# A change to a kernel

A Trainium2 kernel in raw Bass. Each change is traced through the code before it is run; then its result is given, and at the end why.

## The inputs

The reference program's inputs, by name, type and shape:

~~~text
x: float32 [8, 512, 512]
ctx_2048: float32 [8, 77, 1024]
mask_S_fk1: float32 [512]
mask_S_fk0: float32 [512]
L0_xattn_Wq: float32 [512, 1024]
L0_xattn_Wk: float32 [1024, 1024]
L0_xattn_Wv: float32 [1024, 1024]
L0_xattn_Wo: float32 [1024, 512]
L0_xattn_bo: float32 [512]
L0_xattn_token_indices_A: int32 [2]
L0_xattn_token_indices_B: int32 [2]
L1_xattn_wq: float32 [512, 512]
L1_xattn_wk: float32 [1024, 128]
L1_xattn_wv: float32 [1024, 128]
L1_xattn_wo: float32 [512, 512]
L1_xattn_norm_w: float32 [512]
L2_xattn_Wq: float32 [512, 1024]
L2_xattn_Wk: float32 [1024, 1024]
L2_xattn_Wv: float32 [1024, 1024]
L2_xattn_Wo: float32 [1024, 512]
L2_xattn_bo: float32 [512]
L2_xattn_token_indices_A: int32 [2]
L2_xattn_token_indices_B: int32 [2]
L3_xattn_wq: float32 [512, 512]
L3_xattn_wk: float32 [1024, 128]
L3_xattn_wv: float32 [1024, 128]
L3_xattn_wo: float32 [512, 512]
L3_xattn_norm_w: float32 [512]
~~~

## The kernel

This version passes the check below. Parts that the changes do not touch are left out, as marked.

~~~python
from contextlib import ExitStack
import concourse.bass as bass
from concourse import mybir
F32 = mybir.dt.float32
F32R = mybir.dt.float32r
I32 = mybir.dt.int32
ALU = mybir.AluOpType
ACT = mybir.ActivationFunctionType
AX_X = mybir.AxisListType.X
P = 128
B, TOK, D = 8, 512, 512
CTX, CW = 77, 1024
ROWS = B * CTX
KC = CW // P
XC = D // P
PAIRS = 2
GROUPS, GH = 4, 4
TILES = TOK // P
SC = GH * CTX
CH = -(-SC // 3)
CHUNK_ROWS = [min(CH, SC - CH * n) for n in range(3)]
PART = 2048
BLK = 256
HALF = ROWS // 2
SUPPRESS, EPS = 20.0, 1e-5
UNITS2 = 2 * GROUPS
VROWS = [min(P, ROWS - P * r) for r in range(-(-ROWS // P))]
class Kind:
    def __init__(self, name, heads_wide, kv_blocks, pieces, out_chunks):
        self.name = name
        self.Q = heads_wide
        self.blocks = kv_blocks
        self.pieces = pieces
        self.O = out_chunks
        self.DH = 128 * heads_wide // GH
        self.key_dmas = 2 if name == "A" else GH
        queries, acc = [], []
        for u in range(B * GROUPS):
            queries += [("q", u, m) for m in range(self.Q)]
            if name == "B" and u % GROUPS == 0:
                queries.append(("stats", u // GROUPS))
            acc += [("pv", u, m) for m in range(self.Q)]
            if u % GROUPS == GROUPS - 1:
                acc += [("proj", u // GROUPS, m) for m in range(XC)]
        self.at = {item: n for order in (queries, acc) for n, item in enumerate(order)}
        self.queries2, self.acc2 = len(queries) // (B // 2), len(acc) // (B // 2)
# ... lines 47 to 57 left out
KIND_A = Kind("A", 2, *value_pieces(64, 2), 8)
KIND_B = Kind("B", 1, *value_pieces(32, 1), 4)
def three_passes(pe, out, weights, moving, start, stop):
    pe.matmul(out, weights[0], moving[0], start=start, stop=False)
    pe.matmul(out, weights[0], moving[1], start=False, stop=False)
    return pe.matmul(out, weights[1], moving[0], start=False, stop=stop)
def wait_apart(eng, semaphore, value, seen):
    eng.wait_ge(semaphore, value)
    eng.sem_inc(seen, 1)
def context_block(nc, ctxT, kvw, k_scr, v_scr, k1_scr, v1_scr, x_in, stream):
    NJ = PAIRS * GROUPS
    with ExitStack() as ctx:
        def sb(name, shape, dt):
            return ctx.enter_context(nc.sbuf_tensor(name, shape, dt))
        def sem(name):
            return ctx.enter_context(nc.semaphore(name))
        ctx_raw = sb("ctx_raw", [P, KC, ROWS], F32)
        ctx_s = sb("ctx_s", [P, 2, KC, ROWS], F32R)
        w_raw = sb("kvw_raw", [P, 2, KC, BLK], F32)
        w_s = sb("kvw_s", [P, 2, 2, KC, BLK], F32R)
        k_out = sb("k_out", [P, 2, 2, ROWS], F32R)
        v_out = sb("v_out", [P, len(VROWS), 2, BLK], F32R)
        banks = [ctx.enter_context(nc.psum_tensor(f"ctx_bank{i}", [P, 512], F32)) for i in range(8)]
        ctx_loaded, w_loaded = sem("ctx_loaded"), [sem("kw_loaded"), sem("vw_loaded")]
        ctx_hi, ctx_lo = sem("ctx_hi"), sem("ctx_lo")
        w_hi, w_lo = [sem("kw_hi"), sem("vw_hi")], [sem("kw_lo"), sem("vw_lo")]
        k_mm, v_mm = sem("k_mm"), sem("v_mm")
        k_hi, k_lo, v_hi, v_lo = sem("k_hi"), sem("k_lo"), sem("v_hi"), sem("v_lo")
        k_stored, v_stored, x_copied = sem("k_stored"), sem("v_stored"), sem("x_copied")
        sp_seen = sem("ctx_sp_seen")
        NV = len(VROWS)
        FULL = sum(r == P for r in VROWS)
        block = ctx.enter_context(nc.Block())
        @block.sync
        def _(sp):
            for counted in (k_lo, v_lo, k_stored, v_stored):
                sp.sem_inc(counted, 1)
            sp.dma_start(ctx_raw[:, :, :], ctxT).then_inc(ctx_loaded, 16)
            for slot in range(2):
                sp.dma_start(w_raw[:, slot], kvw[slot]).then_inc(w_loaded[slot], 16)
            sp.dma_start(stream, x_in).then_inc(x_copied, 16)
            with sp.Fori(0, NJ) as j:
                for slot in range(2):
                    wait_apart(sp, w_hi[slot], j + 1, sp_seen)
                    wait_apart(sp, w_lo[slot], j + 1, sp_seen)
                    sp.dma_start(w_raw[:, slot], kvw[2 * j + 2 + slot]).then_inc(w_loaded[slot], 16)
                for m in range(2):
                    wait_apart(sp, k_lo, 4 * j + 2 * m + 3, sp_seen)
                    for h in range(2):
                        sp.dma_start(k_scr[j, :, :, m, h].rearrange("b q n -> q b n"),
                                     k_out[:, m, h].bitcast(F32).rearrange("q (b n) -> q b n", b=B))\
                          .then_inc(k_stored, 16)
                wait_apart(sp, v_lo, NV * j + NV + 1, sp_seen)
                sp.dma_start(v_scr[j, 0:FULL * P].rearrange("(r p) s n -> p r s n", p=P),
                             v_out[:, 0:FULL].bitcast(F32)).then_inc(v_stored, 16)
                sp.dma_start(v_scr[j, FULL * P:ROWS], v_out[0:VROWS[-1], FULL].bitcast(F32)).then_inc(v_stored, 16)
            for p in range(PAIRS):
                sp.wait_ge(k_lo, 4 * NJ + 2 * p + 3)
                for h in range(2):
                    sp.dma_start(k1_scr[p, :, :, h].rearrange("b q n -> q b n"),
                                 k_out[:, p, h].bitcast(F32).rearrange("q (b n) -> q b n", b=B))\
                      .then_inc(k_stored, 16)
                sp.wait_ge(v_lo, NV * (NJ + p + 1) + 1)
                for h in range(2):
                    sp.dma_start(v1_scr[p, 0:FULL * P, h].rearrange("(r p) n -> p r n", p=P),
                                 v_out[:, 0:FULL, h, 0:P].bitcast(F32)).then_inc(v_stored, 16)
                sp.dma_start(v1_scr[p, FULL * P:ROWS],
                             v_out[0:VROWS[-1], FULL, :, 0:P].bitcast(F32)).then_inc(v_stored, 16)
            sp.wait_ge(k_stored, 64 * NJ + 32 * PAIRS + 1)
            sp.wait_ge(v_stored, 32 * NJ + 48 * PAIRS + 1)
            sp.wait_ge(x_copied, 16)
        @block.scalar
        def _(act):
            def split_weights(slot, j):
                act.wait_ge(w_loaded[slot], 16 * j + 16)
                if slot == 0:
                    act.wait_ge(k_mm, 4 * j)
                else:
                    act.wait_ge(v_mm, NV * j)
                act.activation(w_s[:, slot, 0], w_raw[:, slot], ACT.Copy).then_inc(w_hi[slot], 1)
            def drain_keys(n, j, stored):
                m, h = n // 2, n % 2
                act.wait_ge(k_mm, 4 * j + n + 1)
                if n == 0:
                    act.wait_ge(k_stored, stored + 1)
                act.activation(k_out[:, m, 0, h * HALF:(h + 1) * HALF], banks[n][:, 0:HALF], ACT.Copy)\
                   .then_inc(k_hi, 1)
            def drain_values(r, item, width, stored):
                act.wait_ge(v_mm, item + 1)
                if r == 0:
                    act.wait_ge(v_stored, stored + 1)
                act.activation(v_out[0:VROWS[r], r, 0, 0:width], banks[4 + r % 4][0:VROWS[r], 0:width], ACT.Copy)\
                   .then_inc(v_hi, 1)
            act.wait_ge(ctx_loaded, 16)
            for k in range(KC):
                act.activation(ctx_s[:, 0, k], ctx_raw[:, k], ACT.Copy).then_inc(ctx_hi, 1)
            split_weights(0, 0)
            split_weights(1, 0)
            with act.Fori(0, NJ) as j:
                for n in range(4):
                    drain_keys(n, j, 64 * j)
                split_weights(0, j + 1)
                for r in range(NV):
                    drain_values(r, NV * j + r, BLK, 32 * j)
                split_weights(1, j + 1)
            for p in range(PAIRS):
                for h in range(2):
                    drain_keys(2 * p + h, NJ, 64 * NJ)
                for r in range(NV):
                    drain_values(r, NV * (NJ + p) + r, P, 32 * NJ + 48 * p)
        @block.vector
        def _(dve):
            def split_weights(slot, j):
                dve.wait_ge(w_hi[slot], j + 1)
                dve.tensor_tensor(w_s[:, slot, 1], w_raw[:, slot], w_s[:, slot, 0].bitcast(F32), ALU.subtract)\
                   .then_inc(w_lo[slot], 1)
            def drain_keys(n, j):
                m, h = n // 2, n % 2
                dve.wait_ge(k_hi, 4 * j + n + 1)
                dve.tensor_tensor(k_out[:, m, 1, h * HALF:(h + 1) * HALF], banks[n][:, 0:HALF],
                                  k_out[:, m, 0, h * HALF:(h + 1) * HALF].bitcast(F32), ALU.subtract)\
                   .then_inc(k_lo, 1)
            def drain_values(r, item, width):
                dve.wait_ge(v_hi, item + 1)
                dve.tensor_tensor(v_out[0:VROWS[r], r, 1, 0:width], banks[4 + r % 4][0:VROWS[r], 0:width],
                                  v_out[0:VROWS[r], r, 0, 0:width].bitcast(F32), ALU.subtract).then_inc(v_lo, 1)
            for k in range(KC):
                dve.wait_ge(ctx_hi, k + 1)
                dve.tensor_tensor(ctx_s[:, 1, k], ctx_raw[:, k], ctx_s[:, 0, k].bitcast(F32), ALU.subtract)\
                   .then_inc(ctx_lo, 1)
            split_weights(0, 0)
            split_weights(1, 0)
            with dve.Fori(0, NJ) as j:
                for n in range(4):
                    drain_keys(n, j)
                split_weights(0, j + 1)
                for r in range(NV):
                    drain_values(r, NV * j + r, BLK)
                split_weights(1, j + 1)
            for p in range(PAIRS):
                for h in range(2):
                    drain_keys(2 * p + h, NJ)
                for r in range(NV):
                    drain_values(r, NV * (NJ + p) + r, P)
        @block.tensor
        def _(pe):
            def keys(n, slot, col):
                h = n % 2
                for k in range(KC):
                    mm = three_passes(pe, banks[n][:, 0:HALF],
                                      [w_s[:, slot, s, k, col:col + P] for s in range(2)],
                                      [ctx_s[:, s, k, h * HALF:(h + 1) * HALF] for s in range(2)],
                                      k == 0, k == KC - 1)
                mm.then_inc(k_mm, 1)
            def values(r, slot, col, width):
                for k in range(KC):
                    mm = three_passes(pe, banks[4 + r % 4][0:VROWS[r], 0:width],
                                      [ctx_s[:, s, k, r * P:r * P + VROWS[r]] for s in range(2)],
                                      [w_s[:, slot, s, k, col:col + width] for s in range(2)],
                                      k == 0, k == KC - 1)
                mm.then_inc(v_mm, 1)
            pe.wait_ge(ctx_lo, KC)
            with pe.Fori(0, NJ) as j:
                pe.wait_ge(w_lo[0], j + 1)
                for n in range(4):
                    pe.wait_ge(k_lo, 4 * j + 1)
                    keys(n, 0, (n // 2) * P)
                pe.wait_ge(w_lo[1], j + 1)
                for r in range(NV):
                    pe.wait_ge(v_lo, NV * j + (2 if r == 4 else 1))
                    values(r, 1, 0, BLK)
            for p in range(PAIRS):
                pe.wait_ge(w_lo[p], NJ + 1)
                for h in range(2):
                    pe.wait_ge(k_lo, 4 * NJ + 1)
                    keys(2 * p + h, p, 0)
                for r in range(NV):
                    pe.wait_ge(v_lo, NV * (NJ + p) + (2 if r == 4 else 1))
                    values(r, p, P, P)
def attention_block(nc, stream, k_scr, v_scr, k1_scr, v1_scr, wqA, woA, wqB, woB, boA, normB, masks, tokens,
                    token_words):
    with ExitStack() as ctx:
        def sb(name, shape, dt):
            return ctx.enter_context(nc.sbuf_tensor(name, shape, dt))
        def sem(name):
            return ctx.enter_context(nc.semaphore(name))
# ... lines 244 to 246 left out
        prob = sb("prob", [P, 2, TILES, SC], F32)
        pT_s = sb("pT_s", [P, 3, 2, TOK], F32R)
        o_s = sb("o_s", [P, 2, 8, TOK], F32R)
        w_s = sb("w_s", [P, 4, 2, PART], F32R)
        stage = sb("stage", [P, PART], F32)
        xsq = sb("xsq", [P, XC, TOK], F32)
        keys_s = sb("keys_s", [P, 2, 2 * SC], F32R)
        vals_s = sb("vals_s", [P, 2, 4, 2, P], F32R)
        x_power = sb("x_power", [P, TOK], F32)
        ident = sb("ident", [P, P], F32)
        mean_w = sb("mean_w", [P, 1], F32)
        mhalf = sb("mhalf", [P, TILES], F32)
        mask_s = sb("mask_s", [P, TOK], F32R)
        hit_s = sb("hit_s", [P, PAIRS, SC], F32R)
        bo = sb("bo", [P, PAIRS, XC], F32)
        nw = sb("nw", [P, PAIRS, XC], F32)
        mx = sb("mx", [P, 2, 4 * GH], F32)
        sums = sb("sums", [P, 2, 4 * GH], F32)
        rinv = sb("rinv", [P, 2, 4 * GH], F32)
        ms = sb("ms", [P, 2, TILES], F32)
        rstd = sb("rstd", [P, 2, TILES], F32)
        hit_now = sb("hit_now", [P, SC], F32R)
        bo_now = sb("bo_now", [P, XC], F32)
        nw_now = sb("nw_now", [P, XC], F32)
        tok_i = sb("tok_i", [P, 8], I32)
        tok_f = sb("tok_f", [P, 2, 8], F32)
        mask_raw, mask_b = xsq[:, 0], xsq[:, 1]
        iota_t = xsq[:, 2, 0:CTX]
        cmp_t = [xsq[:, 2, CTX * (1 + n):CTX * (2 + n)] for n in range(4)]
        def bank(name):
            return ctx.enter_context(nc.psum_tensor(name, [P, 512], F32))
        q_bank = [bank("q_bank0"), bank("q_bank1")]
        s_bank = [bank("s_bank0"), bank("s_bank1")]
        t_bank = [bank("t_bank0"), bank("t_bank1")]
        acc_bank = [bank("acc_bank0"), bank("acc_bank1")]
        consts, cleared, setup_loaded = sem("consts"), sem("setup_cleared"), sem("setup_loaded")
        chain, setup_done, zeroed, picked = sem("dve_chain"), sem("setup_done"), sem("kv_zeroed"), sem("layer_picked")
        sp_seen, pool_seen = sem("sp_seen"), sem("pool_seen")
        class Sems:
            def __init__(self, k):
                self.all = []
                def named(name):
                    self.all.append(sem(f"{k}_{name}"))
                    return self.all[-1]
                self.x_loaded = [named(f"x_loaded{k}") for k in range(XC)]
                self.x_hi, self.x_sq, self.x_power = map(named, ("x_hi", "x_sq", "x_power"))
                self.x_lo = [named("x_lo_dve"), named("x_lo_pool")]
                self.keys_loaded = [named("keys_loaded0"), named("keys_loaded1")]
                self.vals_loaded = [named("vals_loaded0"), named("vals_loaded1")]
                self.q_mm, self.q_hi, self.q_out = map(named, ("q_mm", "q_hi", "q_out"))
                self.s_mm, self.s_max, self.s_sub = map(named, ("s_mm", "s_max", "s_sub"))
                self.p_exp, self.p_sum, self.p_inv, self.p_norm = map(named, ("p_exp", "p_sum", "p_inv", "p_norm"))
                self.t_mm, self.t_hi, self.t_lo = map(named, ("t_mm", "t_hi", "t_lo"))
                self.acc_mm, self.o_hi, self.acc_out = map(named, ("acc_mm", "o_hi", "acc_out"))
                self.rstd_ready = named("rstd_ready")
                self.stored = [named(f"stored{k}") for k in range(XC)]
        sems = {"A": Sems("A"), "B": Sems("B")}
        w_loaded, w_scaled, w_hi, w_lo = map(sem, ("w_loaded", "w_scaled", "w_hi", "w_lo"))
        AHEAD, PER_PAIR = 2, 6
        def weight_count(p, n):
            return PER_PAIR * p + (AHEAD + n + 2)
        def upto(J, per_unit, s, n):
            return J * (UNITS2 * per_unit) + (per_unit * s + n + 1)
        def acc_upto(kind, J, item):
            return J * kind.acc2 + (kind.at[item] + 2)
        def query_upto(kind, J, item):
            return J * kind.queries2 + (kind.at[item] + 2)
        SPLIT_ORDER = (0, 2, 1, 3)
        def x_lo_part(eng, S, J, b, k):
            eng.wait_ge(S.x_hi, 8 * J + (4 * b + SPLIT_ORDER.index(k) + 2))
            eng.tensor_tensor(x_s[:, 1, k], x[:, b % 2, k], x_s[:, 0, k].bitcast(F32), ALU.subtract)\
               .then_inc(S.x_lo[k // 2], 1)
        def layer_before(kind, p):
            return (sems["A"], KIND_A, 4 * p + 4) if kind.name == "B" else (sems["B"], KIND_B, 4 * p)
        def layer_after(kind, p):
            return (sems["B"], 4 * p) if kind.name == "A" else (sems["A"], 4 * p + 4)
        def pipeline(eng, p, first, step, weights=None):
# ... lines 324 to 328 left out
            with eng.Fori(0, B // 2 - 1) as it:
                J = 4 * p + it
# ... lines 331 to 336 left out
        SPLITS = {"A": {(False, 0): (0, 2), (False, 1): (1, 3), (True, 7): (2, 0)},
# ... lines 338 to 342 left out
        block = ctx.enter_context(nc.Block())
        @block.sync
        def _(sp):
            for S in sems.values():
                for counted in S.all:
                    sp.sem_inc(counted, 1)
            for counted in (w_loaded, w_scaled, w_hi, w_lo):
                sp.sem_inc(counted, 1)
            sp.wait_ge(cleared, 1)
            sp.dma_start(mask_raw[0:1], masks[0:1]).then_inc(setup_loaded, 16)
            sp.dma_start(mask_raw[32:33], masks[0:1]).then_inc(setup_loaded, 16)
            sp.dma_start(mask_raw[64:65], masks[1:2]).then_inc(setup_loaded, 16)
            sp.dma_start(mask_raw[96:97], masks[1:2]).then_inc(setup_loaded, 16)
            sp.dma_start(tok_i[:, :], tokens[:, ::token_words].partition_broadcast(P)).then_inc(setup_loaded, 16)
            sp.dma_start(bo[:, :, :], boA).then_inc(setup_loaded, 16)
            sp.dma_start(nw[:, :, :], normB).then_inc(setup_loaded, 16)
            def load_weights(src):
                sp.dma_start(stage[:, :], src).then_inc(w_loaded, 16)
            def load_x(S, b, slot, k):
                sp.dma_start(x[:, slot, k], stream[b][:, k]).then_inc(S.x_loaded[k], 16)
            def load_keys(kind, p, s, b):
                g, slot, loaded = s % GROUPS, s % 2, sems[kind.name].keys_loaded[s % 2]
# ... lines 365 to 389 left out
            def layer(kind, p):
                S = sems[kind.name]
# ... lines 392 to 428 left out
                with sp.Fori(0, B // 2 - 1) as it:
                    J = 4 * p + it
# ... lines 431 to 433 left out
                for s in range(2, UNITS2 + 2):
                    step(4 * p + last, s, last, True)
                    weights(True, s)
            for b in range(2):
                for k in range(XC):
                    if b == 1:
                        sp.wait_ge(sems["A"].x_loaded[k], 17)
                    load_x(sems["A"], b, b, k)
            sp.wait_ge(zeroed, 2)
            for s in range(2):
                load_keys(KIND_A, 0, s, 0)
                load_vals(KIND_A, 0, s, 0)
            for n, src in enumerate((wqA[0, 1], wqA[0, 0], woA[0, 0])):
                if n:
                    sp.wait_ge(w_lo, n + 1)
                load_weights(src)
            with sp.Fori(0, PAIRS) as p:
                layer(KIND_A, p)
                layer(KIND_B, p)
            sp.wait_ge(w_loaded, 16 * (AHEAD + 1 + PER_PAIR * PAIRS) + 1)
            for k in range(XC):
                sp.wait_ge(sems["A"].x_loaded[k], 16 * B * PAIRS + 33)
            for slot in range(2):
                sp.wait_ge(sems["A"].keys_loaded[slot], 16 * KIND_A.key_dmas * (B * GROUPS // 2 * PAIRS + 1) + 1)
                sp.wait_ge(sems["A"].vals_loaded[slot], 16 * len(KIND_A.pieces) * (B * GROUPS // 2 * PAIRS + 1) + 1)
        @block.tensor
        def _(pe):
            def layer(kind, p):
                S = sems[kind.name]
# ... lines 463 to 515 left out
                def values(J, s, m):
                    out = acc_free(J, ("pv", s, m))
                    if m == 0:
                        pe.wait_ge(S.vals_loaded[s % 2], (J * 4 + (s // 2 + 1)) * (16 * len(kind.pieces)) + 1)
                    mine = [i for i, (_, o) in enumerate(kind.blocks) if o == m]
                    for i in mine:
                        n = kind.blocks[i][0]
                        rows = CHUNK_ROWS[n]
                        pe.wait_ge(S.t_lo, upto(J, 3, s, n + 1))
                        mm = three_passes(pe, out[:, :], [vals_s[0:rows, s % 2, i, h] for h in range(2)],
                                          [pT_s[0:rows, n, h] for h in range(2)], i == mine[0], i == mine[-1])
                    mm.then_inc(S.acc_mm, 1)
# ... lines 528 to 592 left out
                    if not a and s % GROUPS == GROUPS - 1 and has_next:
                        stats(J, (s + 1) // GROUPS)
                pipeline(pe, p, first, step)
            pe.wait_ge(consts, 4)
            pe.wait_ge(setup_done, 1)
            with pe.Fori(0, PAIRS) as p:
                layer(KIND_A, p)
                layer(KIND_B, p)
        @block.scalar
        def _(act):
            def layer(kind, p):
                S = sems[kind.name]
# ... lines 605 to 692 left out
                pipeline(act, p, first, step, weights)
            def weights_hi(p, n, part, scaled=False):
                act.wait_ge(w_loaded, 16 * weight_count(p, n) - 15)
                if scaled:
                    act.wait_ge(w_scaled, p + 2)
                act.activation(w_s[:, part, 0], stage[:, :], ACT.Copy).then_inc(w_hi, 1)
            for k in SPLIT_ORDER:
                act.wait_ge(sems["A"].x_loaded[k], 17)
                act.activation(x_s[:, 0, k], x[:, 0, k], ACT.Copy).then_inc(sems["A"].x_hi, 1)
            for n, part in enumerate((1, 0)):
                weights_hi(0, n - AHEAD, part)
            with act.Fori(0, PAIRS) as p:
                layer(KIND_A, p)
                layer(KIND_B, p)
        @block.vector
        def _(dve):
            links = [0]
            def link(ins):
                links[0] += 1
                ins.then_inc(chain, 1)
                dve.wait_ge(chain, links[0])
            link(dve.memset(hit_s[:, :, :].bitcast(F32), 0.0))
            dve.wait_ge(consts, 5)
            dve.wait_ge(setup_loaded, 16 * 7)
            link(dve.tensor_scalar(mask_b, mask_raw, 1.0, SUPPRESS * float(KIND_A.DH) ** 0.5, ALU.subtract, ALU.mult))
            link(dve.tensor_copy(mask_s[:, :], mask_b))
            for row in (32, 96):
                link(dve.tensor_tensor(mask_s[row:row + 1, :], mask_b[row:row + 1], mask_s[row:row + 1, :].bitcast(F32),
                                       ALU.subtract))
            link(dve.tensor_copy(tok_f[:, 0, :], tok_i[:, :]))
            link(dve.tensor_scalar(tok_f[:, 1, :], tok_f[:, 0, :], float(CTX), None, ALU.add))
            for p in range(PAIRS):
                for which in range(2):
                    hits = [(w, 4 * p + 2 * which + i) for w in range(2) for i in range(2)]
                    for n, (w, i) in enumerate(hits):
                        if n == 0:
                            link(dve.tensor_scalar(cmp_t[which], iota_t, tok_f[:, w, i:i + 1], None, ALU.is_equal))
                        else:
                            link(dve.scalar_tensor_tensor(out=cmp_t[which], in0=iota_t, scalar=tok_f[:, w, i:i + 1],
                                                          in1=cmp_t[which], op0=ALU.is_equal, op1=ALU.max))
                link(dve.tensor_tensor(cmp_t[2], cmp_t[0], cmp_t[1], ALU.mult))
                link(dve.tensor_tensor(cmp_t[0], cmp_t[0], cmp_t[2], ALU.subtract))
                for row in (0, 32, 64, 96):
                    link(dve.tensor_copy(hit_s[row:row + 1, p].rearrange("q (h n) -> q h n", h=GH),
                                         cmp_t[row // 64][row:row + 1].unsqueeze(1).broadcast_to([1, GH, CTX])))
            dve.memset(bo_now[:, :], 0.0).then_inc(setup_done, 1)
            dve.wait_ge(setup_done, 1)
            def layer(kind, p):
                S = sems[kind.name]
                Q, a = kind.Q, kind.name == "A"
                def halves(J, s, half):
                    slot = s % 2
                    for t in (2 * half, 2 * half + 1):
                        dve.wait_ge(S.s_mm, upto(J, TILES, s, t + 1))
                        dve.tensor_reduce(mx[:, slot, GH * t:GH * t + GH],
                                          s_bank[t % 2][:, 0:SC].rearrange("q (h n) -> q h n", h=GH),
# ... lines 749 to 846 left out
                def weights(tail, s):
                    if (tail, s) in SPLITS[kind.name]:
                        n, part = SPLITS[kind.name][(tail, s)]
                        if n == 2:
                            dve.wait_ge(w_loaded, 16 * weight_count(p, n) - 15)
                            for k in range(XC):
                                sc = dve.tensor_scalar(stage[:, 512 * k:512 * k + 512], stage[:, 512 * k:512 * k + 512],
                                                       nw_now[:, k:k + 1], None, ALU.mult)
                            sc.then_inc(w_scaled, 1)
                        weights_lo(p, n, part)
                pipeline(dve, p, first, step, weights)
            def weights_lo(p, n, part):
                dve.wait_ge(w_hi, weight_count(p, n))
                dve.tensor_tensor(w_s[:, part, 1], stage[:, :], w_s[:, part, 0].bitcast(F32), ALU.subtract)\
                   .then_inc(w_lo, 1)
            for k in range(2):
                x_lo_part(dve, sems["A"], 0, 0, k)
            for n, part in enumerate((1, 0)):
                weights_lo(0, n - AHEAD, part)
            with dve.Fori(0, PAIRS) as p:
                layer(KIND_A, p)
                layer(KIND_B, p)
        @block.gpsimd
        def _(pool):
            pool.memset(xsq[:, :, :], 0.0).then_inc(cleared, 1)
            pool.memset(ident[:, :], 0.0).then_inc(consts, 1)
            pool.memset(mean_w[:, :], KIND_B.DH / D).then_inc(consts, 1)
            pool.memset(mhalf[:, :], -0.5).then_inc(consts, 1)
            pool.wait_ge(consts, 3)
            pool.wait_ge(cleared, 1)
            pool.affine_select(out=ident[:, :], in_=ident[:, :], compare_op=ALU.not_equal, fill=1.0, base=0,
                               pattern=[[-1, P]], channel_multiplier=1).then_inc(consts, 1)
            pool.iota(iota_t, [[1, CTX]], base=0, channel_multiplier=0,
                      allow_small_or_imprecise_dtypes=True).then_inc(consts, 1)
            def layer(kind, p):
                S = sems[kind.name]
                a = kind.name == "A"
                def x_lo(S, J, b):
                    for k in (2, 3):
                        x_lo_part(pool, S, J, b, k)
                def sum_squares(S, J, b):
                    if b >= 1:
                        pool.wait_ge(S.q_mm, query_upto(kind, J, ("stats", b - 1)))
                    for k in range(1, XC):
                        pool.wait_ge(S.x_sq, 8 * J + (4 * b + k + 2))
# ... lines 892 to 931 left out
                x_lo_part(pool, sems["A"], 0, 0, k)
# ... lines 933 to 935 left out
def build(nc, words):
    def dram(name, shape, dt=F32, kind="ExternalInput"):
        return nc.dram_tensor(name, shape, dt, kind=kind).ap()
    x_in = dram("x_in", (B, P, XC, TOK))
    ctxT = dram("ctxT", (P, KC, ROWS))
    kvw = dram("kvw", (2 * PAIRS * GROUPS + 2, P, KC, BLK))
    wqA, woA = dram("wqA", (PAIRS, 2, P, 2048)), dram("woA", (PAIRS, 2, P, 2048))
    wqB, woB = dram("wqB", (PAIRS, P, 2048)), dram("woB", (PAIRS, P, 2048))
    boA, normB = dram("boA", (P, PAIRS, XC)), dram("normB", (P, PAIRS, XC))
    masks, tokens = dram("masks", (2, TOK)), dram("tokens", (1, 8 * words), I32)
    stream = dram("stream", (B, P, XC, TOK), kind="ExternalOutput")
    k_scr = dram("k_scr", (PAIRS * GROUPS, B, P, 2, 2, CTX), kind="Internal")
    v_scr = dram("v_scr", (PAIRS * GROUPS, ROWS, 2, BLK), kind="Internal")
    k1_scr = dram("k1_scr", (PAIRS, B, P, 2, CTX), kind="Internal")
    v1_scr = dram("v1_scr", (PAIRS, ROWS, 2, P), kind="Internal")
    context_block(nc, ctxT, kvw, k_scr, v_scr, k1_scr, v1_scr, x_in, stream)
    attention_block(nc, stream,
                    k_scr,
                    v_scr.rearrange("j (b t) s n -> j b t s n", b=B),
                    k1_scr,
                    v1_scr.rearrange("j (b t) s n -> j b t s n", b=B),
                    wqA, woA, wqB, woB, boA, normB, masks, tokens, words)
def kernel(**inputs):
    import numpy as np
    import concourse.bacc as bacc
# ... lines 961 to 967 left out
    kvw = []
# ... lines 969 to 975 left out
    A, BB = ("L0", "L2"), ("L1", "L3")
    halves = lambda w, c: np.stack([by_channel(m, c).reshape(P, 2, 2048).transpose(1, 0, 2) for m in w])
    tokens = np.concatenate([arr(f"{l}_xattn_token_indices_{w}") for l in A for w in "AB"])
    words = tokens.dtype.itemsize // 4
# ... lines 980 to 999 left out
~~~

## The check

Each version is built for the chip and then run in the instruction-level simulator with its race detector on. The run must end, and the outputs must be finite and agree with the reference within bounds. A version can fail by a data race, a semaphore race, a deadlock, NaN or inf, wrong values, a read of memory that it has not written, or a refusal by the build. The simulator fills memory that was never written with NaN and refuses most reads of bytes that still belong to an earlier tile.

## Change 1, to the kernel above

~~~diff
--- before.py
+++ after.py
@@ -64,7 +64,40 @@
 def wait_apart(eng, semaphore, value, seen):
     eng.wait_ge(semaphore, value)
     eng.sem_inc(seen, 1)
-def context_block(nc, ctxT, kvw, k_scr, v_scr, k1_scr, v1_scr, x_in, stream):
+class Sems:
+    def __init__(self, nc, ctx, k):
+        self.all = []
+        def named(name):
+            self.all.append(ctx.enter_context(nc.semaphore(f"{k}_{name}")))
+            return self.all[-1]
+        self.x_loaded = [named(f"x_loaded{k}") for k in range(XC)]
+        self.x_hi, self.x_sq, self.x_power = map(named, ("x_hi", "x_sq", "x_power"))
+        self.x_lo = [named("x_lo_dve"), named("x_lo_pool")]
+        self.keys_loaded = [named("keys_loaded0"), named("keys_loaded1")]
+        self.vals_loaded = [named("vals_loaded0"), named("vals_loaded1")]
+        self.q_mm, self.q_hi, self.q_out = map(named, ("q_mm", "q_hi", "q_out"))
+        self.s_mm, self.s_max, self.s_sub = map(named, ("s_mm", "s_max", "s_sub"))
+        self.p_exp, self.p_sum, self.p_inv, self.p_norm = map(named, ("p_exp", "p_sum", "p_inv", "p_norm"))
+        self.t_mm, self.t_hi, self.t_lo = map(named, ("t_mm", "t_hi", "t_lo"))
+        self.acc_mm, self.o_hi, self.acc_out = map(named, ("acc_mm", "o_hi", "acc_out"))
+        self.rstd_ready = named("rstd_ready")
+        self.stored = [named(f"stored{k}") for k in range(XC)]
+class Lasting:
+    def __init__(self, nc, ctx):
+        def sb(name, shape, dt):
+            return ctx.enter_context(nc.sbuf_tensor(name, shape, dt))
+        self.w_s = sb("w_s", [P, 4, 2, PART], F32R)
+        self.ident = sb("ident", [P, P], F32)
+        self.mean_w = sb("mean_w", [P, 1], F32)
+        self.mhalf = sb("mhalf", [P, TILES], F32)
+        self.mask_s = sb("mask_s", [P, TOK], F32R)
+        self.hit_s = sb("hit_s", [P, PAIRS, SC], F32R)
+        self.bo = sb("bo", [P, PAIRS, XC], F32)
+        self.nw = sb("nw", [P, PAIRS, XC], F32)
+        self.sems = {"A": Sems(nc, ctx, "A"), "B": Sems(nc, ctx, "B")}
+        self.weight_sems = [ctx.enter_context(nc.semaphore(n)) for n in ("w_loaded", "w_scaled", "w_hi", "w_lo")]
+def context_block(nc, lasting, ctxT, kvw, k_scr, v_scr, k1_scr, v1_scr, x_in, stream, wqA, boA, normB, masks, tokens,
+                  token_words):
     NJ = PAIRS * GROUPS
     with ExitStack() as ctx:
         def sb(name, shape, dt):
@@ -78,6 +111,14 @@
         k_out = sb("k_out", [P, 2, 2, ROWS], F32R)
         v_out = sb("v_out", [P, len(VROWS), 2, BLK], F32R)
         banks = [ctx.enter_context(nc.psum_tensor(f"ctx_bank{i}", [P, 512], F32)) for i in range(8)]
+        w_A, ident, mean_w, mhalf = lasting.w_s, lasting.ident, lasting.mean_w, lasting.mhalf
+        mask_s, hit_s, bo, nw = lasting.mask_s, lasting.hit_s, lasting.bo, lasting.nw
+        wqA_raw = sb("wqA_raw", [P, PART], F32)
+        tok_i = sb("tok_i", [P, 8], I32)
+        tok_f = sb("tok_f", [P, 2, 8], F32)
+        mask_raw, mask_b = ctx_raw[:, 0, 0:TOK], ctx_raw[:, 1, 0:TOK]
+        iota_t = ctx_raw[:, 2, 0:CTX]
+        cmp_t = [ctx_raw[:, 2, CTX * (1 + n):CTX * (2 + n)] for n in range(3)]
         ctx_loaded, w_loaded = sem("ctx_loaded"), [sem("kw_loaded"), sem("vw_loaded")]
         ctx_hi, ctx_lo = sem("ctx_hi"), sem("ctx_lo")
         w_hi, w_lo = [sem("kw_hi"), sem("vw_hi")], [sem("kw_lo"), sem("vw_lo")]
@@ -85,6 +126,8 @@
         k_hi, k_lo, v_hi, v_lo = sem("k_hi"), sem("k_lo"), sem("v_hi"), sem("v_lo")
         k_stored, v_stored, x_copied = sem("k_stored"), sem("v_stored"), sem("x_copied")
         sp_seen = sem("ctx_sp_seen")
+        consts, cleared, setup_loaded, chain = map(sem, ("consts", "setup_cleared", "setup_loaded", "dve_chain"))
+        wqA_loaded, wqA_hi, wqA_lo = map(sem, ("wqA_loaded", "wqA_hi", "wqA_lo"))
         NV = len(VROWS)
         FULL = sum(r == P for r in VROWS)
         block = ctx.enter_context(nc.Block())
@@ -95,7 +138,18 @@
             sp.dma_start(ctx_raw[:, :, :], ctxT).then_inc(ctx_loaded, 16)
             for slot in range(2):
                 sp.dma_start(w_raw[:, slot], kvw[slot]).then_inc(w_loaded[slot], 16)
+            sp.wait_ge(cleared, 1)
+            sp.dma_start(mask_raw[0:1], masks[0:1]).then_inc(setup_loaded, 16)
+            sp.dma_start(mask_raw[32:33], masks[0:1]).then_inc(setup_loaded, 16)
+            sp.dma_start(mask_raw[64:65], masks[1:2]).then_inc(setup_loaded, 16)
+            sp.dma_start(mask_raw[96:97], masks[1:2]).then_inc(setup_loaded, 16)
+            sp.dma_start(tok_i[:, :], tokens[:, ::token_words].partition_broadcast(P)).then_inc(setup_loaded, 16)
+            sp.dma_start(bo[:, :, :], boA).then_inc(setup_loaded, 16)
+            sp.dma_start(nw[:, :, :], normB).then_inc(setup_loaded, 16)
+            sp.dma_start(wqA_raw[:, :], wqA[0, 0]).then_inc(wqA_loaded, 16)
             sp.dma_start(stream, x_in).then_inc(x_copied, 16)
+            for counted in [*lasting.sems["A"].all, *lasting.sems["B"].all, *lasting.weight_sems]:
+                sp.sem_inc(counted, 1)
             with sp.Fori(0, NJ) as j:
                 for slot in range(2):
                     wait_apart(sp, w_hi[slot], j + 1, sp_seen)
@@ -111,6 +165,8 @@
                 sp.dma_start(v_scr[j, 0:FULL * P].rearrange("(r p) s n -> p r s n", p=P),
                              v_out[:, 0:FULL].bitcast(F32)).then_inc(v_stored, 16)
                 sp.dma_start(v_scr[j, FULL * P:ROWS], v_out[0:VROWS[-1], FULL].bitcast(F32)).then_inc(v_stored, 16)
+            sp.wait_ge(wqA_lo, 1)
+            sp.dma_start(wqA_raw[:, :], wqA[0, 1]).then_inc(wqA_loaded, 16)
             for p in range(PAIRS):
                 sp.wait_ge(k_lo, 4 * NJ + 2 * p + 3)
                 for h in range(2):
@@ -148,11 +204,15 @@
                     act.wait_ge(v_stored, stored + 1)
                 act.activation(v_out[0:VROWS[r], r, 0, 0:width], banks[4 + r % 4][0:VROWS[r], 0:width], ACT.Copy)\
                    .then_inc(v_hi, 1)
+            def split_queries(half):
+                act.wait_ge(wqA_loaded, 16 * half + 16)
+                act.activation(w_A[:, half, 0], wqA_raw[:, :], ACT.Copy).then_inc(wqA_hi, 1)
             act.wait_ge(ctx_loaded, 16)
             for k in range(KC):
                 act.activation(ctx_s[:, 0, k], ctx_raw[:, k], ACT.Copy).then_inc(ctx_hi, 1)
             split_weights(0, 0)
             split_weights(1, 0)
+            split_queries(0)
             with act.Fori(0, NJ) as j:
                 for n in range(4):
                     drain_keys(n, j, 64 * j)
@@ -161,6 +221,8 @@
                     drain_values(r, NV * j + r, BLK, 32 * j)
                 split_weights(1, j + 1)
             for p in range(PAIRS):
+                if p == 1:
+                    split_queries(1)
                 for h in range(2):
                     drain_keys(2 * p + h, NJ, 64 * NJ)
                 for r in range(NV):
@@ -181,12 +243,46 @@
                 dve.wait_ge(v_hi, item + 1)
                 dve.tensor_tensor(v_out[0:VROWS[r], r, 1, 0:width], banks[4 + r % 4][0:VROWS[r], 0:width],
                                   v_out[0:VROWS[r], r, 0, 0:width].bitcast(F32), ALU.subtract).then_inc(v_lo, 1)
+            def split_queries(half):
+                dve.wait_ge(wqA_hi, half + 1)
+                dve.tensor_tensor(w_A[:, half, 1], wqA_raw[:, :], w_A[:, half, 0].bitcast(F32), ALU.subtract)\
+                   .then_inc(wqA_lo, 1)
             for k in range(KC):
                 dve.wait_ge(ctx_hi, k + 1)
                 dve.tensor_tensor(ctx_s[:, 1, k], ctx_raw[:, k], ctx_s[:, 0, k].bitcast(F32), ALU.subtract)\
                    .then_inc(ctx_lo, 1)
             split_weights(0, 0)
             split_weights(1, 0)
+            links = [0]
+            def link(ins):
+                links[0] += 1
+                ins.then_inc(chain, 1)
+                dve.wait_ge(chain, links[0])
+            link(dve.memset(hit_s[:, :, :].bitcast(F32), 0.0))
+            dve.wait_ge(consts, 5)
+            dve.wait_ge(setup_loaded, 16 * 7)
+            link(dve.tensor_scalar(mask_b, mask_raw, 1.0, SUPPRESS * float(KIND_A.DH) ** 0.5, ALU.subtract, ALU.mult))
+            link(dve.tensor_copy(mask_s[:, :], mask_b))
+            for row in (32, 96):
+                link(dve.tensor_tensor(mask_s[row:row + 1, :], mask_b[row:row + 1], mask_s[row:row + 1, :].bitcast(F32),
+                                       ALU.subtract))
+            link(dve.tensor_copy(tok_f[:, 0, :], tok_i[:, :]))
+            link(dve.tensor_scalar(tok_f[:, 1, :], tok_f[:, 0, :], float(CTX), None, ALU.add))
+            for p in range(PAIRS):
+                for which in range(2):
+                    hits = [(w, 4 * p + 2 * which + i) for w in range(2) for i in range(2)]
+                    for n, (w, i) in enumerate(hits):
+                        if n == 0:
+                            link(dve.tensor_scalar(cmp_t[which], iota_t, tok_f[:, w, i:i + 1], None, ALU.is_equal))
+                        else:
+                            link(dve.scalar_tensor_tensor(out=cmp_t[which], in0=iota_t, scalar=tok_f[:, w, i:i + 1],
+                                                          in1=cmp_t[which], op0=ALU.is_equal, op1=ALU.max))
+                link(dve.tensor_tensor(cmp_t[2], cmp_t[0], cmp_t[1], ALU.mult))
+                link(dve.tensor_tensor(cmp_t[0], cmp_t[0], cmp_t[2], ALU.subtract))
+                for row in (0, 32, 64, 96):
+                    link(dve.tensor_copy(hit_s[row:row + 1, p].rearrange("q (h n) -> q h n", h=GH),
+                                         cmp_t[row // 64][row:row + 1].unsqueeze(1).broadcast_to([1, GH, CTX])))
+            split_queries(0)
             with dve.Fori(0, NJ) as j:
                 for n in range(4):
                     drain_keys(n, j)
@@ -195,10 +291,25 @@
                     drain_values(r, NV * j + r, BLK)
                 split_weights(1, j + 1)
             for p in range(PAIRS):
+                if p == 1:
+                    split_queries(1)
                 for h in range(2):
                     drain_keys(2 * p + h, NJ)
                 for r in range(NV):
                     drain_values(r, NV * (NJ + p) + r, P)
+        @block.gpsimd
+        def _(pool):
+            pool.wait_ge(ctx_lo, KC)
+            pool.memset(ctx_raw[:, 0:3], 0.0).then_inc(cleared, 1)
+            pool.memset(ident[:, :], 0.0).then_inc(consts, 1)
+            pool.memset(mean_w[:, :], KIND_B.DH / D).then_inc(consts, 1)
+            pool.memset(mhalf[:, :], -0.5).then_inc(consts, 1)
+            pool.wait_ge(consts, 3)
+            pool.wait_ge(cleared, 1)
+            pool.affine_select(out=ident[:, :], in_=ident[:, :], compare_op=ALU.not_equal, fill=1.0, base=0,
+                               pattern=[[-1, P]], channel_multiplier=1).then_inc(consts, 1)
+            pool.iota(iota_t, [[1, CTX]], base=0, channel_multiplier=0,
+                      allow_small_or_imprecise_dtypes=True).then_inc(consts, 1)
         @block.tensor
         def _(pe):
             def keys(n, slot, col):
@@ -234,8 +345,7 @@
                 for r in range(NV):
                     pe.wait_ge(v_lo, NV * (NJ + p) + (2 if r == 4 else 1))
                     values(r, p, P, P)
-def attention_block(nc, stream, k_scr, v_scr, k1_scr, v1_scr, wqA, woA, wqB, woB, boA, normB, masks, tokens,
-                    token_words):
+def attention_block(nc, lasting, stream, k_scr, v_scr, k1_scr, v1_scr, wqA, woA, wqB, woB):
     with ExitStack() as ctx:
         def sb(name, shape, dt):
             return ctx.enter_context(nc.sbuf_tensor(name, shape, dt))
@@ -247,19 +357,11 @@
         prob = sb("prob", [P, 2, TILES, SC], F32)
         pT_s = sb("pT_s", [P, 3, 2, TOK], F32R)
         o_s = sb("o_s", [P, 2, 8, TOK], F32R)
-        w_s = sb("w_s", [P, 4, 2, PART], F32R)
         stage = sb("stage", [P, PART], F32)
         xsq = sb("xsq", [P, XC, TOK], F32)
         keys_s = sb("keys_s", [P, 2, 2 * SC], F32R)
         vals_s = sb("vals_s", [P, 2, 4, 2, P], F32R)
         x_power = sb("x_power", [P, TOK], F32)
-        ident = sb("ident", [P, P], F32)
-        mean_w = sb("mean_w", [P, 1], F32)
-        mhalf = sb("mhalf", [P, TILES], F32)
-        mask_s = sb("mask_s", [P, TOK], F32R)
-        hit_s = sb("hit_s", [P, PAIRS, SC], F32R)
-        bo = sb("bo", [P, PAIRS, XC], F32)
-        nw = sb("nw", [P, PAIRS, XC], F32)
         mx = sb("mx", [P, 2, 4 * GH], F32)
         sums = sb("sums", [P, 2, 4 * GH], F32)
         rinv = sb("rinv", [P, 2, 4 * GH], F32)
@@ -268,43 +370,21 @@
         hit_now = sb("hit_now", [P, SC], F32R)
         bo_now = sb("bo_now", [P, XC], F32)
         nw_now = sb("nw_now", [P, XC], F32)
-        tok_i = sb("tok_i", [P, 8], I32)
-        tok_f = sb("tok_f", [P, 2, 8], F32)
-        mask_raw, mask_b = xsq[:, 0], xsq[:, 1]
-        iota_t = xsq[:, 2, 0:CTX]
-        cmp_t = [xsq[:, 2, CTX * (1 + n):CTX * (2 + n)] for n in range(4)]
+        w_s, ident, mean_w, mhalf = lasting.w_s, lasting.ident, lasting.mean_w, lasting.mhalf
+        mask_s, hit_s, bo, nw = lasting.mask_s, lasting.hit_s, lasting.bo, lasting.nw
         def bank(name):
             return ctx.enter_context(nc.psum_tensor(name, [P, 512], F32))
         q_bank = [bank("q_bank0"), bank("q_bank1")]
         s_bank = [bank("s_bank0"), bank("s_bank1")]
         t_bank = [bank("t_bank0"), bank("t_bank1")]
         acc_bank = [bank("acc_bank0"), bank("acc_bank1")]
-        consts, cleared, setup_loaded = sem("consts"), sem("setup_cleared"), sem("setup_loaded")
-        chain, setup_done, zeroed, picked = sem("dve_chain"), sem("setup_done"), sem("kv_zeroed"), sem("layer_picked")
+        zeroed, picked = sem("kv_zeroed"), sem("layer_picked")
         sp_seen, pool_seen = sem("sp_seen"), sem("pool_seen")
-        class Sems:
-            def __init__(self, k):
-                self.all = []
-                def named(name):
-                    self.all.append(sem(f"{k}_{name}"))
-                    return self.all[-1]
-                self.x_loaded = [named(f"x_loaded{k}") for k in range(XC)]
-                self.x_hi, self.x_sq, self.x_power = map(named, ("x_hi", "x_sq", "x_power"))
-                self.x_lo = [named("x_lo_dve"), named("x_lo_pool")]
-                self.keys_loaded = [named("keys_loaded0"), named("keys_loaded1")]
-                self.vals_loaded = [named("vals_loaded0"), named("vals_loaded1")]
-                self.q_mm, self.q_hi, self.q_out = map(named, ("q_mm", "q_hi", "q_out"))
-                self.s_mm, self.s_max, self.s_sub = map(named, ("s_mm", "s_max", "s_sub"))
-                self.p_exp, self.p_sum, self.p_inv, self.p_norm = map(named, ("p_exp", "p_sum", "p_inv", "p_norm"))
-                self.t_mm, self.t_hi, self.t_lo = map(named, ("t_mm", "t_hi", "t_lo"))
-                self.acc_mm, self.o_hi, self.acc_out = map(named, ("acc_mm", "o_hi", "acc_out"))
-                self.rstd_ready = named("rstd_ready")
-                self.stored = [named(f"stored{k}") for k in range(XC)]
-        sems = {"A": Sems("A"), "B": Sems("B")}
-        w_loaded, w_scaled, w_hi, w_lo = map(sem, ("w_loaded", "w_scaled", "w_hi", "w_lo"))
-        AHEAD, PER_PAIR = 2, 6
+        sems = lasting.sems
+        w_loaded, w_scaled, w_hi, w_lo = lasting.weight_sems
+        PER_PAIR = 6
         def weight_count(p, n):
-            return PER_PAIR * p + (AHEAD + n + 2)
+            return PER_PAIR * p + (n + 2)
         def upto(J, per_unit, s, n):
             return J * (UNITS2 * per_unit) + (per_unit * s + n + 1)
         def acc_upto(kind, J, item):
@@ -343,19 +423,8 @@
         block = ctx.enter_context(nc.Block())
         @block.sync
         def _(sp):
-            for S in sems.values():
-                for counted in S.all:
-                    sp.sem_inc(counted, 1)
-            for counted in (w_loaded, w_scaled, w_hi, w_lo):
-                sp.sem_inc(counted, 1)
-            sp.wait_ge(cleared, 1)
-            sp.dma_start(mask_raw[0:1], masks[0:1]).then_inc(setup_loaded, 16)
-            sp.dma_start(mask_raw[32:33], masks[0:1]).then_inc(setup_loaded, 16)
-            sp.dma_start(mask_raw[64:65], masks[1:2]).then_inc(setup_loaded, 16)
-            sp.dma_start(mask_raw[96:97], masks[1:2]).then_inc(setup_loaded, 16)
-            sp.dma_start(tok_i[:, :], tokens[:, ::token_words].partition_broadcast(P)).then_inc(setup_loaded, 16)
-            sp.dma_start(bo[:, :, :], boA).then_inc(setup_loaded, 16)
-            sp.dma_start(nw[:, :, :], normB).then_inc(setup_loaded, 16)
+            for k in range(XC):
+                sp.dma_start(x[:, 0, k], stream[0][:, k]).then_inc(sems["A"].x_loaded[k], 16)
             def load_weights(src):
                 sp.dma_start(stage[:, :], src).then_inc(w_loaded, 16)
             def load_x(S, b, slot, k):
@@ -434,23 +503,18 @@
                 for s in range(2, UNITS2 + 2):
                     step(4 * p + last, s, last, True)
                     weights(True, s)
-            for b in range(2):
-                for k in range(XC):
-                    if b == 1:
-                        sp.wait_ge(sems["A"].x_loaded[k], 17)
-                    load_x(sems["A"], b, b, k)
+            load_weights(woA[0, 0])
             sp.wait_ge(zeroed, 2)
             for s in range(2):
                 load_keys(KIND_A, 0, s, 0)
                 load_vals(KIND_A, 0, s, 0)
-            for n, src in enumerate((wqA[0, 1], wqA[0, 0], woA[0, 0])):
-                if n:
-                    sp.wait_ge(w_lo, n + 1)
-                load_weights(src)
+            for k in range(XC):
+                sp.wait_ge(sems["A"].x_loaded[k], 17)
+                load_x(sems["A"], 1, 1, k)
             with sp.Fori(0, PAIRS) as p:
                 layer(KIND_A, p)
                 layer(KIND_B, p)
-            sp.wait_ge(w_loaded, 16 * (AHEAD + 1 + PER_PAIR * PAIRS) + 1)
+            sp.wait_ge(w_loaded, 16 * (1 + PER_PAIR * PAIRS) + 1)
             for k in range(XC):
                 sp.wait_ge(sems["A"].x_loaded[k], 16 * B * PAIRS + 33)
             for slot in range(2):
@@ -593,8 +657,6 @@
                     if not a and s % GROUPS == GROUPS - 1 and has_next:
                         stats(J, (s + 1) // GROUPS)
                 pipeline(pe, p, first, step)
-            pe.wait_ge(consts, 4)
-            pe.wait_ge(setup_done, 1)
             with pe.Fori(0, PAIRS) as p:
                 layer(KIND_A, p)
                 layer(KIND_B, p)
@@ -699,44 +761,11 @@
             for k in SPLIT_ORDER:
                 act.wait_ge(sems["A"].x_loaded[k], 17)
                 act.activation(x_s[:, 0, k], x[:, 0, k], ACT.Copy).then_inc(sems["A"].x_hi, 1)
-            for n, part in enumerate((1, 0)):
-                weights_hi(0, n - AHEAD, part)
             with act.Fori(0, PAIRS) as p:
                 layer(KIND_A, p)
                 layer(KIND_B, p)
         @block.vector
         def _(dve):
-            links = [0]
-            def link(ins):
-                links[0] += 1
-                ins.then_inc(chain, 1)
-                dve.wait_ge(chain, links[0])
-            link(dve.memset(hit_s[:, :, :].bitcast(F32), 0.0))
-            dve.wait_ge(consts, 5)
-            dve.wait_ge(setup_loaded, 16 * 7)
-            link(dve.tensor_scalar(mask_b, mask_raw, 1.0, SUPPRESS * float(KIND_A.DH) ** 0.5, ALU.subtract, ALU.mult))
-            link(dve.tensor_copy(mask_s[:, :], mask_b))
-            for row in (32, 96):
-                link(dve.tensor_tensor(mask_s[row:row + 1, :], mask_b[row:row + 1], mask_s[row:row + 1, :].bitcast(F32),
-                                       ALU.subtract))
-            link(dve.tensor_copy(tok_f[:, 0, :], tok_i[:, :]))
-            link(dve.tensor_scalar(tok_f[:, 1, :], tok_f[:, 0, :], float(CTX), None, ALU.add))
-            for p in range(PAIRS):
-                for which in range(2):
-                    hits = [(w, 4 * p + 2 * which + i) for w in range(2) for i in range(2)]
-                    for n, (w, i) in enumerate(hits):
-                        if n == 0:
-                            link(dve.tensor_scalar(cmp_t[which], iota_t, tok_f[:, w, i:i + 1], None, ALU.is_equal))
-                        else:
-                            link(dve.scalar_tensor_tensor(out=cmp_t[which], in0=iota_t, scalar=tok_f[:, w, i:i + 1],
-                                                          in1=cmp_t[which], op0=ALU.is_equal, op1=ALU.max))
-                link(dve.tensor_tensor(cmp_t[2], cmp_t[0], cmp_t[1], ALU.mult))
-                link(dve.tensor_tensor(cmp_t[0], cmp_t[0], cmp_t[2], ALU.subtract))
-                for row in (0, 32, 64, 96):
-                    link(dve.tensor_copy(hit_s[row:row + 1, p].rearrange("q (h n) -> q h n", h=GH),
-                                         cmp_t[row // 64][row:row + 1].unsqueeze(1).broadcast_to([1, GH, CTX])))
-            dve.memset(bo_now[:, :], 0.0).then_inc(setup_done, 1)
-            dve.wait_ge(setup_done, 1)
             def layer(kind, p):
                 S = sems[kind.name]
                 Q, a = kind.Q, kind.name == "A"
@@ -861,23 +890,11 @@
                    .then_inc(w_lo, 1)
             for k in range(2):
                 x_lo_part(dve, sems["A"], 0, 0, k)
-            for n, part in enumerate((1, 0)):
-                weights_lo(0, n - AHEAD, part)
             with dve.Fori(0, PAIRS) as p:
                 layer(KIND_A, p)
                 layer(KIND_B, p)
         @block.gpsimd
         def _(pool):
-            pool.memset(xsq[:, :, :], 0.0).then_inc(cleared, 1)
-            pool.memset(ident[:, :], 0.0).then_inc(consts, 1)
-            pool.memset(mean_w[:, :], KIND_B.DH / D).then_inc(consts, 1)
-            pool.memset(mhalf[:, :], -0.5).then_inc(consts, 1)
-            pool.wait_ge(consts, 3)
-            pool.wait_ge(cleared, 1)
-            pool.affine_select(out=ident[:, :], in_=ident[:, :], compare_op=ALU.not_equal, fill=1.0, base=0,
-                               pattern=[[-1, P]], channel_multiplier=1).then_inc(consts, 1)
-            pool.iota(iota_t, [[1, CTX]], base=0, channel_multiplier=0,
-                      allow_small_or_imprecise_dtypes=True).then_inc(consts, 1)
             def layer(kind, p):
                 S = sems[kind.name]
                 a = kind.name == "A"
@@ -948,13 +965,16 @@
     v_scr = dram("v_scr", (PAIRS * GROUPS, ROWS, 2, BLK), kind="Internal")
     k1_scr = dram("k1_scr", (PAIRS, B, P, 2, CTX), kind="Internal")
     v1_scr = dram("v1_scr", (PAIRS, ROWS, 2, P), kind="Internal")
-    context_block(nc, ctxT, kvw, k_scr, v_scr, k1_scr, v1_scr, x_in, stream)
-    attention_block(nc, stream,
-                    k_scr,
-                    v_scr.rearrange("j (b t) s n -> j b t s n", b=B),
-                    k1_scr,
-                    v1_scr.rearrange("j (b t) s n -> j b t s n", b=B),
-                    wqA, woA, wqB, woB, boA, normB, masks, tokens, words)
+    with ExitStack() as ctx:
+        lasting = Lasting(nc, ctx)
+        context_block(nc, lasting, ctxT, kvw, k_scr, v_scr, k1_scr, v1_scr, x_in, stream, wqA, boA, normB, masks,
+                      tokens, words)
+        attention_block(nc, lasting, stream,
+                        k_scr,
+                        v_scr.rearrange("j (b t) s n -> j b t s n", b=B),
+                        k1_scr,
+                        v1_scr.rearrange("j (b t) s n -> j b t s n", b=B),
+                        wqA, woA, wqB, woB)
 def kernel(**inputs):
     import numpy as np
     import concourse.bacc as bacc
~~~

### Trace

1. The hunks, in order.
   - `Sems` moves to module level. `Lasting` holds `w_s`, `ident`, `mean_w`, `mhalf`, `mask_s`, `hit_s`, `bo`, `nw`, two `Sems` and four weight semaphores.
   - `context_block` gains `wqA_raw`, `tok_i`, `tok_f`, aliases of `ctx_raw[:, 0:3]`, and seven semaphores.
   - Its SP gains seven setup loads, the `wqA` loads and the initial `sem_inc`s.
   - Its ACT and DVE gain `split_queries`; DVE gains the linked mask and hit chain; a GpSimd stream is added.
   - `attention_block` loses those buffers, the setup, `AHEAD`, the `consts`/`setup_done` waits, the `bo_now` memset and the `xsq` clear.
   - SP's first loads are reordered, and the final `w_loaded` count changes.
   - `build` wraps both blocks in one `ExitStack`.

2. Space in the context block, in bytes per partition.
   - Old buffers: `ctx_raw` 8·616·4 = 19712, `ctx_s` 39424, `w_raw` 16384, `kvw_s` 32768, `k_out` 9856, `v_out` 5·2·256·4 = 10240. Sum 128384.
   - Lasting: 65536 + 512 + 4 + 16 + 2048 + 2464 + 32 + 32 = 70644.
   - New scratch: 8192 + 32 + 64 = 8288.
   - Total 207316, against about 208 KiB = 212992 usable as the Trainium skill's SBUF page gives it. The margin is about 5,500 bytes, which rounding of a few small tensors does not consume.
   - The attention block holds less than before. Semaphores: 34·2 + 4 lasting plus 26 in the context block is 98, below the 256 on the core, of which some are reserved.

3. Does the clear of `ctx_raw[:, 0:3]` meet a reader of the context? Pool runs `pool.wait_ge(ctx_lo, KC)`. Each of the eight `ctx_lo` increments belongs to a DVE subtract of `ctx_raw[:, k]`, which itself waited `ctx_hi >= k + 1` from ACT's read. ACT and DVE are the only readers, since PE reads `ctx_s`. The load was waited by ACT through `ctx_loaded`. All accesses precede the memset.

4. Setup loads and scratch.
   - SP issues the mask loads after `sp.wait_ge(cleared, 1)`, so the rows land on zeroed bytes.
   - Pool's `iota` follows its own wait on `cleared`, and writes columns 0 to 76 of row 2. `cmp_t` covers 77 to 307, inside 616, and only indices 0 to 2 are used.
   - DVE waits `consts >= 5` (three memsets, `affine_select`, `iota`) and `setup_loaded >= 112`, which is all seven loads. No partial sum can meet 112.
   - `mask_b` is row 1 of the cleared area and is written by DVE after those waits.
   - `tok_i`, `bo` and `nw` are loaded by the same seven. Dependent setup operations on DVE are linked by `chain`, which the stale-read warning of the VectorE page calls for.

5. Can the new waits form a cycle?
   - SP holds at `cleared` with the context load and both first `w_raw` loads already issued. ACT and DVE can finish the context split, `cleared` fires, and SP continues.
   - DVE finishes `split_weights(0, 0)` and `(1, 0)` before its setup waits, using loads issued before SP's wait.
   - ACT's `split_queries(0)` needs `wqA_loaded >= 16`, which SP issues straight after the setup loads. SP enters its loop and waits `w_lo[slot] >= 1`, already due.
   - DVE then enters its loop once `wqA_hi >= 1`. No engine waits on a later one.

6. The second query half. After its loop SP waits `wqA_lo >= 1`. That follows DVE's read, which follows ACT's read through `wqA_hi`, so overwriting `wqA_raw` is ordered. The second load takes `wqA_loaded` to 32. ACT at `p == 1` waits 32; DVE waits `wqA_hi >= 2`. The load is issued before SP starts the pair loop, so `p = 1` cannot hang. The wait at 16 cannot be met by pieces of the second load, because that load is issued only after the wait has passed.

7. Who orders `w_A[:, 1, 1]`, whose final `wqA_lo` of 2 nobody waits for, before attention's PE reads it? The write precedes DVE's pair 1 drains in its queue. The Trainium skill says VectorE's queue is strict FIFO, and that an operation not held may start early, so a bare queue order deserves care. Here DVE then waits on `k_hi` and `v_hi` and runs seven further PSUM drains. The last raises `v_lo` to 36, and SP waits `NV * (NJ + p + 1) + 1` = 51 for p = 1.
   Correction: v_lo's last value is 5·10 + 1 = 51; the 36 is wrong. SP's final stores wait on that, so the context block ends after it. Moreover the kernel's `w_scaled` increment on only the last of four scales, read whole by ACT, uses the same in-queue ordering.

8. Lasting semaphores. Each gets 1 from SP's `sem_inc` in the context block, and no wait on them exists until the second block. `x_loaded` is 1, then 17 after batch 0; ACT waits 17. SP waits 17 before the batch 1 load of that chunk, so the increments stay ordered. The batch 1 load now comes after `zeroed >= 2`; the lines raising `zeroed` are left out, and no printed line makes them depend on batch 1.

9. Weight counts. Before, two query halves preceded n = 0.
   - Now the first load is `woA[0, 0]`, raising `w_loaded` to 17. `weight_count(0, 0)` = 2, and 16·2 − 15 = 17 agrees.
   - `w_hi` becomes 2 and DVE's wait is 2.
   - The last trip, p = 1, n = 0: weight_count 8; seven loads give 113 = 16·8 − 15.
   - The last count, 16·13 + 1 = 209, is one load plus six per pair over two pairs.
   - `SPLITS["A"][(False, 0)]` = (0, 2) puts n = 0 in part 2, so parts 0 and 1 remain the queries. `w_A[:, half]` takes `wqA[0, half]`, the same pairing as before.

10. Removed blocks.
    - PE's `consts` and `setup_done` waits guarded `ident`, `mean_w` and `mask_s`, now all finished in the earlier block, whose DVE had waited for all five `consts`.
    - `xsq` no longer needs clearing for the masks. Its writers, like the copy into `bo_now`, lie in left-out lines, so the removed `bo_now` memset cannot be checked completely. The printed memset carried the completion count `setup_done`; `picked` stays.

11. The first attention load writes `x[:, 0]` without the old `cleared` wait. Could it strike context buffers still in use? SP issued the preceding block's last waits itself: `k_stored` and `v_stored` follow every drain, and those follow the last matmuls through `v_mm`. `x_copied` covers `stream`. Pool's last write is covered by DVE's `consts >= 5`. The load is ordered.

12. Weighing: no printed fault was found. The riskiest new access is Pool's clear of `ctx_raw[:, 0:3]`, closed by `pool.wait_ge(ctx_lo, KC)`. Remaining doubt lies in the hidden users of `bo_now` and `xsq` and the margin of about 5,500 bytes. A pass is forecast.

Verdict before the run: it passes the check (chance of passing: 83 in 100).

### Result

The version passed the check.

## Why change 1 passed

A near version failed with a semaphore race:

~~~text
SemaphoreRace: Activation (I-15302) increments semaphore 134:A_x_hi from 2 to 3 and is not ordered after DVE (I-18971)'s wait for it >= 2, which can be met by SP (I-1198) (incremented it to 1) and also by this update: on hardware the wait may pass after either.
~~~

From that version to this one (the hunks that bear on the fault; 3 others are left out):

~~~diff
--- before.py
+++ after.py
@@ -129,4 +149,6 @@
             sp.dma_start(wqA_raw[:, :], wqA[0, 0]).then_inc(wqA_loaded, 16)
             sp.dma_start(stream, x_in).then_inc(x_copied, 16)
+            for counted in [*lasting.sems["A"].all, *lasting.sems["B"].all, *lasting.weight_sems]:
+                sp.sem_inc(counted, 1)
             with sp.Fori(0, NJ) as j:
                 for slot in range(2):
@@ -422,9 +426,4 @@
             for k in range(XC):
                 sp.dma_start(x[:, 0, k], stream[0][:, k]).then_inc(sems["A"].x_loaded[k], 16)
-            for S in sems.values():
-                for counted in S.all:
-                    sp.sem_inc(counted, 1)
-            for counted in (w_loaded, w_scaled, w_hi, w_lo):
-                sp.sem_inc(counted, 1)
             def load_weights(src):
                 sp.dma_start(stage[:, :], src).then_inc(w_loaded, 16)
~~~

The easiest place to break was the seeding of the counted semaphores. Every count assumes one extra increment from SP, and the old setup waits that followed the seeding in the attention block are gone.

In the near version SP issued the four `x[:, 0, k]` loads first and seeded afterwards. `self.all` lists the four `x_loaded` before `x_hi`, so ACT's `act.wait_ge(sems["A"].x_loaded[k], 17)` could pass (16 + 1) before SP seeded `x_hi`. DVE's wait for `A_x_hi` >= 2 could then be met by SP's seed plus one ACT increment, or by two ACT increments. The message names this: SP (I-1198), ACT (I-15302) raising 2 to 3, DVE (I-18971). The rule is that an increment which a wait did not count, but by which the wait can also be met, must be ordered after the wait, or after the increments that the wait counted; here ACT's second increment was ordered after neither the wait nor SP's seed.

The passing version has `for counted in [*lasting.sems["A"].all, *lasting.sems["B"].all, *lasting.weight_sems]:` in the context block's SP stream, ahead of the attention block's loads. ACT needs 17, hence a load that SP issued after all seeds, so `x_hi` is already 1. The kernel before change 1 also seeded first and loaded `x` later.

By the counts, a late seed could only delay that DVE wait; harm on a chip is not run.

The trace in hindsight. The forecast was right. Step 8 came nearest: "no wait on them exists until the second block" is true of the seeds. It then followed only `x_loaded` and never put `x_hi`, the semaphore of the near failure, through the first trip.

Step 7 is false in "The last raises `v_lo` to 36"; its own correction is right: 5·10 + 1 = 51. The space total 207316, the 98 semaphores and the counts 17, 113 and 209 recount.

Step 12 picked Pool's clear as riskiest, although the seeding was the place that broke next door. Steps 8 and 10 left `zeroed`, `bo_now` and `xsq` to left-out lines; the pass settles them for the check, but not for the chip.

To carry over. When setup moves between blocks, check that each seeding `sem_inc` still precedes, in the same issuing stream, the first load whose completion lets another engine increment that semaphore; follow every seeded semaphore, not just the one the load raises.
